# A change to a kernel

A Trainium2 kernel in Tile. Each change is traced through the code before it is run; then its result is given, and at the end why.

## The inputs

The reference program's inputs, by name, type and shape:

~~~text
x: float32 [4, 256, 256]
fside_BxSxS_0: float32 [4, 256, 256]
cond_512: float32 [4, 64]
L0_cond_w: float32 [256]
L0_cond_u: float32 [256]
L0_attn_w_qkv: float32 [256, 8192]
L0_attn_w_z: float32 [256, 4096]
L0_attn_w_b: float32 [256, 32]
L0_attn_w_a: float32 [256, 32]
L0_attn_conv_w: float32 [8192, 4]
L0_attn_dt_bias: float32 [32]
L0_attn_a_log: float32 [32]
L0_attn_norm_w: float32 [128]
L0_attn_w_out: float32 [4096, 256]
L0_cond2_w: float32 [256]
L0_cond2_u: float32 [256]
L0_ffn_gate_w: float32 [64, 256]
L0_ffn_gate_bias: float32 [64]
L0_ffn_w1: float32 [64, 64, 256]
L0_ffn_w2: float32 [64, 256, 64]
L0_ffn_shared_up: float32 [256, 256]
L0_ffn_shared_down: float32 [256, 256]
L1_cond_w: float32 [256]
L1_cond_u: float32 [256]
L1_attn_W_in: float32 [1024, 256]
L1_attn_conv_w: float32 [512, 512]
L1_attn_W_x: float32 [160, 512]
L1_attn_W_dt: float32 [512, 128]
L1_attn_b_dt: float32 [512]
L1_attn_D: float32 [512]
L1_attn_W_out: float32 [256, 512]
L1_cond2_w: float32 [256]
L1_cond2_u: float32 [256]
L1_ffn_w_router: float32 [256, 8]
L1_ffn_w_fc: float32 [8, 256, 256]
L1_ffn_w_proj: float32 [8, 256, 256]
~~~

## The kernel

This version passes the check below. Parts that the changes do not touch are left out, as marked.

~~~python
from contextlib import ExitStack
import numpy as np
import concourse.bass as bass
import concourse.tile as tile
from concourse import mybir
from concourse._compat import with_exitstack
F32 = mybir.dt.float32
AF = mybir.ActivationFunctionType
ALU = mybir.AluOpType
AX = mybir.AxisListType
PSUM = bass.MemoryType.PSUM
P = 128
B, T, C = 4, 256, 256
NTOK = B * T
NH = 16
BIG = 3.0e38
KM, LT, IDENT, SL = range(4)
def _constants():
    r = np.arange(P)[:, None]
    c = np.arange(P)[None, :]
    m = np.zeros((P, 4, P), np.float32)
    m[:, KM] = -1.0 * (r < c)
    m[:, LT] = r <= c
    m[:, IDENT] = r == c
    m[:, SL] = r > c
    return m
def _rows_of_eye():
    eye = np.eye(32, dtype=np.float32).reshape(16, 2, 32).swapaxes(0, 1)
    return np.ascontiguousarray(np.tile(eye, (P // 2, 1, 1)).reshape(P, 512))
def _lower8():
    g = np.arange(8)
    m = (g[None, :] < g[:, None]).astype(np.float32)
    return np.ascontiguousarray(np.broadcast_to(m[None], (P, 8, 8)))
def _rows(a, n=P):
    k = a.shape[0] // n
    return np.ascontiguousarray(a.reshape(k, n, *a.shape[1:]).swapaxes(0, 1))
def _halves(a):
    return np.ascontiguousarray(a.reshape(P, 2, 2, NTOK // 2).transpose(2, 0, 1, 3))
def _all(a):
    return np.ascontiguousarray(np.broadcast_to(a[None], (P, *a.shape)))
# ... lines 41 to 60 left out
    wo = i["L0_attn_w_out"].reshape(NH, 2, P, C)
# ... lines 62 to 84 left out
def _over(ap, axis, n):
    ap = ap.unsqueeze(axis)
    shape = list(ap.shape)
    shape[axis] = n
    return ap.to_broadcast(shape)
class Ordered:
    def __init__(self, tc, engine):
        self._tc, self._engine = tc, engine
    def __getattr__(self, name):
        f = getattr(self._engine, name)
        def call(*a, **k):
            return self._tc.keep_in_program_order(f(*a, **k))
        return call
class Engines:
    def __init__(self, tc):
        for name in ("tensor", "vector", "scalar", "gpsimd", "sync"):
            setattr(self, name, Ordered(tc, getattr(tc.nc, name)))
class Buf:
    def __init__(self, tape, pool, shape, tag, name, bufs, tile=None):
        self.pool, self.shape, self.tag, self.name, self.bufs = pool, shape, tag, name, bufs
        self.tile, self.history, self.left = tile, [], 0
        if bufs is not None:
            self.slots = tape.slots.setdefault(tag, Slots(bufs))
            self.turn = self.slots.made
            self.slots.made += 1
    def __call__(self):
        if self.tile is None:
            self.tile = self.pool.tile(
                self.shape, F32, name=self.name, tag=self.tag, bufs=self.bufs
            )
        return self.tile
class Slots:
    def __init__(self, bufs):
        self.free, self.made, self.turn, self.in_turn = [0.0] * bufs, 0, 0, True
class Op:
    __slots__ = (
        "engine cost late emit before after waits bufs new port table due start ready order"
    ).split()
class Tape:
    ENGINES = ("PE", "DVE", "ACT", "POOL", "SP")
    HOP = 0.2
    def __init__(self):
        self.ops, self.slots = [], {}
    def op(self, engine, cost, emit, r=(), w=(), port=False, table=None, due=None, late=0.0):
        o = Op()
        o.engine, o.cost, o.emit, o.late, o.table, o.due = engine, cost, emit, late, table, due
        o.port = port or engine == "POOL"
        o.before, o.after, o.bufs, o.new = set(), [], [], []
        o.order = n = len(self.ops)
        for accesses, write in ((r, False), (w, True)):
            for at in accesses:
                buf, parts = at if isinstance(at, tuple) else (at, None)
                for other, its, wrote in buf.history:
                    if (write or wrote) and (parts is None or its is None or parts & its):
                        o.before.add(other)
                if write and parts is None:
                    buf.history.clear()
                buf.history.append((n, parts, write))
                if buf.bufs is not None and buf not in o.bufs:
                    o.bufs.append(buf)
                    buf.left += 1
                    if buf.left == 1:
                        o.new.append(buf)
        o.before.discard(n)
        for i in o.before:
            self.ops[i].after.append(n)
        o.waits, o.ready = len(o.before), 0.0
        self.ops.append(o)
    def hop(self, a, b):
        return a.late + (self.HOP if a.engine != b.engine else 0.0)
    def urgency(self):
        latest = [0.0] * len(self.ops)
        for o in reversed(self.ops):
            ends = [latest[i] - self.hop(o, self.ops[i]) for i in o.after]
            if o.due is not None:
                ends.append(o.due)
            latest[o.order] = min(ends) - o.cost
        return latest
    def place(self, o):
        t = 0.0
        for buf in o.new:
            slots = buf.slots
            if not slots.free or (slots.in_turn and slots.turn != buf.turn):
                return None
            t = max(t, min(slots.free))
        return t
    def run(self):
        latest = self.urgency()
        free = dict.fromkeys(self.ENGINES, 0.0)
        port, table = 0.0, None
        waiting = {e: [] for e in self.ENGINES}
        for o in self.ops:
            if not o.waits:
                waiting[o.engine].append(o)
        todo = len(self.ops)
        while todo:
            best = None
            for e, ops in waiting.items():
                starts = []
                for o in ops:
                    place = self.place(o)
                    if place is not None:
                        at = max(free[e], o.ready, place, port if o.port else 0.0)
                        starts.append((at, o))
                if not starts:
                    continue
                first = min(at for at, _ in starts) + 0.05
                if best is not None and first >= best[0] + 0.05:
                    continue
                most = min(
                    (
                        latest[o.order]
                        + (SWITCH if o.table not in (None, table) else 0.0),
                        o.order,
                        at,
                    )
                    for at, o in starts
                    if at <= first
                )
                best = (most[2], self.ops[most[1]])
            if best is None:
                raise RuntimeError("no operation can start")
            at, o = best
            todo -= 1
            waiting[o.engine].remove(o)
            o.start, end = at, at + o.cost
            if o.table not in (None, table):
                table = o.table
                end += LOAD
            free[o.engine] = end
            if o.port:
                port = max(port, end)
            for buf in o.new:
                buf.slots.free.remove(min(buf.slots.free))
                buf.slots.turn += 1
            for buf in o.bufs:
                buf.left -= 1
                if not buf.left:
                    buf.slots.free.append(end + o.late + self.HOP)
            for i in o.after:
                other = self.ops[i]
                other.waits -= 1
                other.ready = max(other.ready, end + self.hop(o, other))
                if not other.waits:
                    waiting[other.engine].append(other)
        for o in sorted(self.ops, key=lambda o: (o.start, o.order)):
            o.emit()
class Now:
    def __init__(self):
        self.slots = {}
    def op(self, engine, cost, emit, *_, **__):
        emit()
SWITCH, LOAD = 6.0, 1.3
UNIT = 40.0
def _mm(n, count=1):
    return count * {512: 0.86, 256: 0.43, 128: 0.222, 64: 0.17, 32: 0.08}[n]
def _act(n):
    return 0.2 + 0.00078 * n
def _dve(n):
    return 0.16 + 0.00104 * n
def _pool(n):
    return 0.1 + 0.0023 * n
def _quarter(i, n=32):
    return slice(n * i, n * i + n)
class Group:
    def __init__(self, p, s, g):
        self.p, self.tag = p, f"{s}_{g}"
        self.units = [Unit(p, s, 2 * g + i, self, i) for i in range(2)]
        self.X = self.buf([P, 16, P], "X", 3)
        self.Tc = self.buf([P, 16, 32], "Tc", 2)
        self.T64 = p.T64[g % 2]
        self.due = (s * NH // 2 + g + 1) * 2 * UNIT
    def buf(self, shape, tag, bufs, pool=None):
        return self.p.buf(pool or self.p.up, shape, tag, self.tag, bufs)
    def declare(self):
        for u in self.units:
            u.products()
        self.small_inverses()
        for u in self.units:
            u.values()
            u.inverse()
            u.outputs()
        for u in self.units:
            u.normed()
        self.project()
    def small_inverses(self):
        p = self.p
        e, op = p.e, p.tape.op
        R = self.buf([P, 32, 32], "Rt", 1)
        for m in range(4):
            def emit(m=m):
                at = _quarter(m)
                block = self.X()[at, :, at].rearrange("p q i -> p i q")
                e.vector.transpose(R()[at], _over(block, 3, 2))
            op("DVE", _dve(1024), emit, [self.X], [(R, {m})])
        X = self.buf([P, 16, 32], "xs", 1, p.psum)
        op(
# ... lines 282 to 286 left out
        )
        for j in range(31):
            c, i = j // 2 + 1, 31 - j
            prod = self.buf([P, 136], "prod", 2)
            def emit(j=j, c=c, i=i, prod=prod):
                part = prod()[:, : c * i].rearrange("p (c i) -> p c i", i=i)
                e.vector.tensor_tensor(
                    part,
                    X()[:, :c, j : j + 1].to_broadcast([P, c, i]),
                    _over(R()[:, j + 1 :, j], 1, c),
                    ALU.mult,
                )
                to = X()[:, :c, j + 1 :]
                e.vector.tensor_tensor(to, to, part, ALU.add)
            op("DVE", 2 * _dve(c * i), emit, [R], [X, prod])
        Xc = self.buf([P, 16, 32], "Xc", 1)
        op(
# ... lines 304 to 337 left out
    def project(self):
        p, s = self.p, self.units[0].s
        e, op = p.e, p.tape.op
        for cc in range(2):
            ps = p.ps(f"wo{cc}_{self.tag}")
            def emit(cc=cc, ps=ps):
                for i, u in enumerate(self.units):
                    for v in range(2):
                        e.tensor.matmul(
                            ps(),
                            u.wo()[:, v, cc * P : cc * P + P],
                            u.oT()[:, v, :],
                            start=i == 0 and v == 0,
                            stop=i == 1 and v == 1,
                        )
            op("PE", _mm(512, 4), emit, [x for u in self.units for x in (u.wo, u.oT)], [ps])
            def add(cc=cc, ps=ps):
                to = p.xT[s][:, cc, :]
                e.vector.tensor_tensor(to, to, ps(), ALU.add)
            op("DVE", _dve(512), add, [ps], [(p.xTb[s], {cc})], due=self.due)
class Unit:
    def __init__(self, p, s, h, group, place):
        self.p, self.s, self.h, self.group, self.place = p, s, h, group, place
        self.tag = f"{h}_{s}"
    def buf(self, shape, tag, bufs, pool=None, name=None):
        return self.p.buf(pool or self.p.up, shape, tag, f"{name or ''}{self.tag}", bufs)
    def load(self, name, bufs=2):
        p = self.p
        to = self.buf([P, 2, 256], name, bufs)
        p.tape.op(
            "SP",
            0.1,
            lambda: p.e.sync.dma_start(out=to(), in_=p.t[name][self.h]),
            [],
            [to],
            late=3.0,
        )
        return to
    def four(self, x, n):
        return x[self.s][:, n, 2 * self.h : 2 * self.h + 2, :].rearrange("p v b -> p (v b)")
    def problems(self, ps, lhsT, rhs, transpose=False):
        e = self.p.e
        for q in range(4):
            o = ps()[:, q * P : q * P + P]
            if transpose:
                e.tensor.transpose(o, lhsT(q), rhs(q))
            else:
                e.tensor.matmul(o, lhsT(q), rhs(q), start=True, stop=True)
    def convolved(self, w, at, ci, name):
        p, s = self.p, self.s
        e, op = p.e, p.tape.op
        ps = p.ps(f"cv{name}_{self.tag}")
        acc = self.buf([P, 2, T], "acc", 3, name=name)
        def product():
            for k in range(2):
                e.tensor.matmul(
                    ps(),
                    w()[:, k, at * P : at * P + P],
                    p.act[s][:, k, :],
                    start=k == 0,
                    stop=k == 1,
                )
        def psv():
            return ps().rearrange("p (b t) -> p b t", b=2)
        op("PE", _mm(512, 2), product, [w, p.actb[s]], [ps])
        op(
            "ACT",
            0.69,
            lambda: e.scalar.activation(acc(), psv(), AF.Copy, scale=p.convw[:, ci, 3:4]),
            [ps],
            [acc],
        )
        for d in (1, 2, 3):
            def tap(d=d):
                to = acc()[:, :, d:]
                e.vector.scalar_tensor_tensor(
                    to,
                    psv()[:, :, : T - d],
                    p.convw[:, ci, 3 - d : 4 - d],
                    to,
                    ALU.mult,
                    ALU.add,
                )
            op("DVE", 0.74, tap, [ps], [acc])
        return acc
    def products(self):
        p, s, h = self.p, self.s, self.h
        e, op = p.e, p.tape.op
        ident = p.const(IDENT)
        gate = p.gateb[s]
        w = self.load("wqk")
        kq = self.kq = [self.buf([P, 2, 2, P], "kq0", 2), self.buf([P, 2, 2, P], "kq1", 4)]
        for j, at in ((1, 0), (0, 1)):
            acc = self.convolved(w, at, at * NH + h, "qk"[j == 0])
            for n in range(2):
                def emit(n=n, j=j, acc=acc):
                    e.scalar.activation(
                        kq[n]()[:, :, j, :], acc()[:, :, n * P : n * P + P], AF.Silu
                    )
                op("ACT", _act(256), emit, [acc], [(kq[n], {j})], table="silu")
        kqm = []
        for n in range(2):
            ps = p.ps(f"gram{n}_{self.tag}")
            m = self.buf([P, 2, 2, P], "kqm", 2, name=n)
            kqm.append(m)
            def gram(n=n, ps=ps):
                for b in range(2):
                    e.tensor.matmul(
                        ps()[:, b * 256 : b * 256 + 256],
                        kq[n]()[:, b, 0, :],
                        kq[n]()[:, b].rearrange("p j d -> p (j d)"),
                        start=True,
                        stop=True,
                    )
            op("PE", _mm(256, 2), gram, [kq[n]], [ps])
            def masked(m=m, ps=ps):
                e.vector.tensor_tensor(
                    m().rearrange("p j b d -> p b j d"),
                    ps().rearrange("p (b j d) -> p b j d", b=2, j=2),
                    _over(p.consts[:, KM : LT + 1, :], 1, 2),
                    ALU.mult,
                )
            op("DVE", _dve(512), masked, [ps], [m])
        sums = self.buf([P, 2, 4], "sums", 2)
        junk = self.buf([P, P], "junk", 1)
        self.k_tok = self.buf([P, 2, P], "k_tok", 4)
        for j in range(2):
            ps = p.ps(f"kt{j}_{self.tag}")
            def turn(j=j, ps=ps):
                for n in range(2):
                    for b in range(2):
                        at = (2 * n + b) * P
                        e.tensor.transpose(ps()[:, at : at + P], kq[n]()[:, b, j, :], ident)
            op("PE", 0.44, turn, [(kq[0], {j}), (kq[1], {j})], [ps])
            if j == 0:
                def keep(ps=ps):
                    e.scalar.copy(
                        self.k_tok(), ps()[:, :256].rearrange("p (b d) -> p b d", b=2)
                    )
                op("ACT", _act(256), keep, [ps], [self.k_tok])
            def squares(j=j, ps=ps):
                for q in range(4):
                    e.scalar.activation(
                        junk(),
                        ps()[:, q * P : q * P + P],
                        AF.Square,
                        accum_out=sums()[:, j, q : q + 1],
                    )
            op("ACT", 1.95, squares, [ps], [junk, (sums, {j})])
        k2, ki = self.buf([P, 4], "k2", 2), self.buf([P, 2, 2], "ki", 2)
        c = self.c = self.buf([P, 2, 2, 2], "c", 4)
        self.kn, self.eo, self.dc = (self.buf([P, 4], x, 4) for x in ("kn", "eo", "dc"))
        tt = e.gpsimd.tensor_tensor
        op(
            "POOL",
            0.15,
            lambda: tt(k2(), sums()[:, 0, :], p.eps[:, 0, :], ALU.add),
            [(sums, {0})],
            [k2],
        )
        op(
            "DVE",
            0.18,
            lambda: e.vector.reciprocal(ki().rearrange("p n b -> p (n b)"), k2()),
            [k2],
            [ki],
        )
        def weights():
            tt(c(), p.beta[s][:, :, 2 * h : 2 * h + 2, :], _over(ki(), 2, 2), ALU.mult)
        op("POOL", 0.2, weights, [ki, gate], [c])
        op(
# ... lines 509 to 516 left out
            [c, gate],
            [self.dc],
        )
        op(
            "POOL",
            1.05,
            lambda: tt(self.kn(), k2(), p.half[:, :4], ALU.pow),
            [k2],
            [self.kn],
        )
        def small():
            tt(self.eo(), sums()[:, 1, :], p.eps[:, 0, :], ALU.add)
            tt(self.eo(), self.eo(), p.eps[:, 1, :], ALU.mult)
        op("POOL", 0.3, small, [(sums, {1})], [self.eo])
        self.attnT = {}
        for n in range(2):
            slg, dec = self.buf([P, 4, P], "slg", 1, name=n), self.buf([P, 4, P], "dec", 1, name=n)
            at = self.attnT[n] = self.buf([P, 4, P], "attnT", 7, name=n)
            ps = p.ps(f"dec{n}_{self.tag}")
            def steps(n=n, slg=slg):
                tt(slg(), _over(p.const(SL), 1, 4), _over(self.four(p.g, n), 2, P), ALU.mult)
            op("POOL", 1.05, steps, [gate], [slg])
            op(
                "PE",
                _mm(128, 4),
                lambda ps=ps, slg=slg: self.problems(
                    ps, lambda q: slg()[:, q, :], lambda q: p.const(LT)
                ),
                [slg],
                [ps],
            )
# ... lines 548 to 556 left out
            )
            def weighted(n=n, dec=dec):
                w = c()[:, n].rearrange("p v b -> p (v b)")
                tt(dec(), dec(), _over(w, 2, P), ALU.mult)
            op("POOL", 1.06, weighted, [c], [dec])
            for j in range(2):
                def masked(n=n, j=j, dec=dec, at=at):
                    to = self.rows(n) if j == 0 else at()
                    tt(
                        to.rearrange("p (v b) d -> p v b d", v=2),
                        dec().rearrange("p (v b) d -> p v b d", v=2),
                        _over(kqm[n]()[:, j], 1, 2),
                        ALU.mult,
                    )
                out = (self.group.X, self.parts(n)) if j == 0 else at
                op("POOL", 1.28, masked, [dec, kqm[n]], [out])
    BLOCKS = [(0, 0), (1, 1), (2, 2), (3, 3), (0, 1), (2, 3), (0, 2)]
    def parts(self, *ns, blocks=None):
        return {(self.place, n, *b) for n in ns or (0, 1) for b in blocks or self.BLOCKS}
    def rows(self, n):
        at = 8 * self.place + 4 * n
        return self.group.X()[:, at : at + 4, :]
    def values(self):
        p, h = self.p, self.h
        e, op = p.e, p.tape.op
        w = self.load("wv")
        self.vo = self.buf([P, 2, 2, 2, P], "vo", 3)
        for v in range(2):
            acc = self.convolved(w, v, 2 * NH + 2 * h + v, f"v{v}")
            op(
                "ACT",
                _act(512),
                lambda acc=acc: e.scalar.activation(acc(), acc(), AF.Silu),
                [],
                [acc],
                table="silu",
            )
            ps = p.ps(f"vt{v}_{self.tag}")
            def turn(acc=acc, ps=ps):
                for n in range(2):
                    for b in range(2):
                        at = (2 * n + b) * P
                        e.tensor.transpose(
                            ps()[:, at : at + P], acc()[:, b, n * P : n * P + P], p.const(IDENT)
                        )
            op("PE", 0.44, turn, [acc], [ps])
            def scaled(v=v, ps=ps):
                norms = self.kn().rearrange("p (n b) -> p n b", n=2).unsqueeze(3)
                e.vector.tensor_tensor(
                    self.vo()[:, :, v],
                    ps().rearrange("p (n b d) -> p n b d", n=2, b=2),
                    norms.to_broadcast([P, 2, 2, P]),
                    ALU.mult,
                )
            op("DVE", _dve(512), scaled, [ps, self.kn], [(self.vo, {(0, v), (1, v)})])
    def inverse(self):
        p, group = self.p, self.group
        e, op = p.e, p.tape.op
        at = slice(8 * self.place, 8 * self.place + 8)
        T64 = group.T64[0][:, at, :]
        def X(i, j):
            return group.X()[_quarter(i), at, _quarter(j)]
        def product(out, i, lhsT, rhs, n=32):
            for q in range(8):
                e.tensor.matmul(
                    out[_quarter(i, n), q * n : q * n + n],
                    lhsT[:, q, :],
                    rhs[:, q, :],
                    start=True,
                    stop=True,
                )
        def got(ps, i, n=32):
            return ps()[_quarter(i, n), : 8 * n].rearrange("p (q d) -> p q d", d=n)
# ... lines 630 to 632 left out
        }
        def evict(engine, n, to, ps, i, size, w):
            cost, copy = copies[engine]
            op(engine, cost(n), lambda: copy(to(), got(ps, i, size)), [ps], [w])
        U = self.buf([P, 8, 32], "U", 2)
# ... lines 638 to 691 left out
    def outputs(self):
        p, s = self.p, self.s
        e, op = p.e, p.tape.op
        vo, kq, gate = self.vo, self.kq[1], p.gateb[s]
        wz = self.load("wz")
        cost = _mm(128, 4)
        def v3(ps):
            return ps().rearrange("p (q d) -> p q d", d=P)
        def vob(n):
            return vo()[:, n].rearrange("p v b d -> p (v b) d")
        def vop(n):
            return (vo, {(n, 0), (n, 1)})
        def four(tag, bufs, name=None):
            return self.buf([P, 4, P], tag, bufs, name=name)
        def product(name, lhsT, rhs, r):
            ps = p.ps(f"{name}_{self.tag}")
            op("PE", cost, lambda: self.problems(ps, lhsT, rhs), r, [ps])
            return ps
        def copied(to, ps, w):
            op("ACT", _act(512), lambda: e.scalar.copy(to(), v3(ps)), [ps], [w])
        def new_values(n, rhs, r):
            ps = product(
                f"vn{n}",
                lambda q: self.rows(n)[:, q, :],
                lambda q: rhs()[:, q, :],
                [(self.group.X, self.parts(n)), r],
            )
            vn = four("vn", 2, n)
            copied(vn, ps, vn)
            return vn
        kd = self.buf([P, 2, 2, P], "kd", 1)
        def decayed():
            w = self.dc().rearrange("p (v b) -> p v b", v=2).unsqueeze(3)
            e.gpsimd.tensor_tensor(
                kd(), _over(self.k_tok(), 1, 2), w.to_broadcast([P, 2, 2, P]), ALU.mult
            )
# ... lines 728 to 747 left out
        rest = four("rest", 1)
        def without(ps=ps):
            negated = self.four(p.eGn, 1)
            for q in range(4):
                e.vector.scalar_tensor_tensor(
                    rest()[:, q, :],
                    ps()[:, q * P : q * P + P],
                    negated[:, q : q + 1],
                    vob(1)[:, q, :],
                    ALU.mult,
                    ALU.add,
                )
# ... lines 760 to 767 left out
        def grown(ps=ps):
            e.vector.tensor_tensor(qs(), v3(ps), _over(self.four(p.eG, 1), 2, P), ALU.mult)
# ... lines 770 to 773 left out
            def gated(n=n, ps=ps):
                for b in range(2):
                    for k in range(2):
                        e.tensor.matmul(
                            ps()[:, b * 256 : b * 256 + 256],
                            p.tokens(4 * s + 2 * b + n)[:, k, :],
                            wz()[:, k, :],
                            start=k == 0,
                            stop=k == 1,
                        )
            op("PE", _mm(256, 4), gated, [wz, p.actb[s]], [ps])
            def silu(n=n, ps=ps):
                e.scalar.activation(
                    zs()[:, n].rearrange("p v b d -> p b v d"),
                    ps().rearrange("p (b v d) -> p b v d", b=2, v=2),
                    AF.Silu,
                )
            op("ACT", _act(512), silu, [ps], [(zs, {n})], table="silu")
        vn1 = new_values(1, rest, rest)
        ps = product(
            "at1",
            lambda q: self.attnT[1]()[:, q, :],
            lambda q: vn1()[:, q, :],
            [self.attnT[1], vn1],
        )
        op(
# ... lines 800 to 805 left out
    def normed(self):
        p = self.p
        e, op = p.e, p.tape.op
        vo, zs = self.vo, self.zs
        tt = e.gpsimd.tensor_tensor
        junk = self.buf([P, P], "junk", 1, name="o")
        for n in range(2):
            part = (vo, {(n, 0), (n, 1)})
            rs = self.buf([P, 2, 2], "rs", 2, name=n)
            def o(n=n):
                return vo()[:, n].rearrange("p v b d -> p (v b) d")
            def flat(rs=rs):
                return rs().rearrange("p v b -> p (v b)")
            def squares(o=o, flat=flat):
                for q in range(4):
                    e.scalar.activation(
                        junk(), o()[:, q, :], AF.Square, accum_out=flat()[:, q : q + 1]
                    )
            op("ACT", 1.95, squares, [part], [junk, rs])
            def root(n=n, rs=rs, flat=flat):
                tt(rs(), rs(), _over(self.eo()[:, 2 * n : 2 * n + 2], 1, 2), ALU.add)
                tt(flat(), flat(), p.neghalf[:, :4], ALU.pow)
            op("POOL", 1.2, root, [self.eo], [rs])
            op(
                "POOL",
# ... lines 831 to 845 left out
        for v in range(2):
            ps = p.ps(f"ot{v}_{self.tag}")
            def turn(v=v, ps=ps):
                for b in range(2):
                    for n in range(2):
                        at = (2 * b + n) * P
                        e.tensor.transpose(
                            ps()[:, at : at + P], vo()[:, n, v, b, :], p.const(IDENT)
                        )
            op("PE", 0.44, turn, [(vo, {(0, v), (1, v)})], [ps])
            op(
                "ACT",
# ... lines 858 to 861 left out
                [ps],
                [(self.oT, {v})],
            )
        self.wo = self.load("wo", 3)
class Program:
    def __init__(self, ctx, tc, t):
        self.ctx, self.tc, self.nc, self.t = ctx, tc, tc.nc, t
        nc = self.nc
        keep = self.keep = ctx.enter_context(tc.tile_pool(name="keep", bufs=1))
        def load(name, engine=None):
            src = t[name]
            to = keep.tile(list(src.shape), F32, name=f"sb_{name}", tag=name)
            (engine or nc.sync).dma_start(out=to, in_=src)
            return to
        def loaded(name, half, engine):
            shape = list(t[name].shape[1:])
            to = keep.tile(shape, F32, name=f"sb_{name}{half}", tag=f"{name}{half}")
            engine.dma_start(out=to, in_=t[name][half])
            return to
        self.cond = load("cond", nc.scalar)
        self.wu = load("wu", nc.scalar)
        self.fT = [loaded("fT", 0, nc.sync)]
        self.xT = [loaded("xT", 0, nc.scalar)]
        self.wba = load("wba", nc.scalar)
        self.dta = load("dta", nc.scalar)
        self.consts = load("consts")
        self.convw = load("convw")
        self.normw = load("normw", nc.scalar)
        self.eye = load("eye", nc.scalar)
        self.fT.append(loaded("fT", 1, nc.sync))
        self.xT.append(loaded("xT", 1, nc.scalar))
        self.act = {}
        self.neghalf = keep.tile([P, 8], F32, name="neghalf", tag="neghalf")
        nc.vector.memset(self.neghalf, -0.5)
        self.half = keep.tile([P, 8], F32, name="half", tag="half")
        nc.vector.memset(self.half, 0.5)
        self.eps = keep.tile([P, 2, 4], F32, name="eps", tag="eps")
        nc.vector.memset(self.eps[:, 0, :], 1e-6)
        nc.vector.memset(self.eps[:, 1, :], 1e-6 * P * P)
        nc.vector.tensor_scalar_mul(self.normw, self.normw, float(P) ** 0.5)
        self.T64 = [keep.tile([64, 16, 64], F32, name=f"T64{i}", tag=f"T64{i}") for i in range(2)]
        for to in self.T64:
            nc.gpsimd.memset(to, 0.0)
        self.tape = Tape()
        self.e = Engines(tc)
        self.T64 = [(to, self.stays(f"T64{i}")) for i, to in enumerate(self.T64)]
        self.xTb, self.actb, self.gateb = (
            [self.stays(f"{n}{s}") for s in range(2)] for n in ("xT", "act", "gates")
        )
        self.ratio_pool = ctx.enter_context(tc.tile_pool(name="ratio", bufs=4))
        self.scr = ctx.enter_context(tc.tile_pool(name="scr", bufs=1))
        self.ratios = {}
        self.cond_scalars()
    def buf(self, pool, shape, tag, name, bufs):
        return Buf(self.tape, pool, shape, tag, f"{tag}_{name}", bufs)
    def stays(self, name):
        return Buf(self.tape, None, None, None, name, None)
    def ps(self, name):
        ps = Buf(self.tape, self.psum, [P, 512], "ps", f"ps_{name}", 7)
        ps.slots.in_turn = False
        return ps
    def const(self, at):
        return self.consts[:, at, :]
    def cond_scalars(self):
        nc, keep = self.nc, self.keep
        tf = keep.tile([P, B], F32, name="tf", tag="tf")
        nc.vector.tensor_reduce(tf, self.cond, AX.X, ALU.add)
        nc.scalar.activation(tf, tf, AF.Sigmoid)
        tfd = keep.tile([P, B], F32, name="tfd", tag="tfd")
        nc.vector.tensor_scalar(tfd, tf, 0.5, 0.5, ALU.mult, ALU.add)
        self.tfo = keep.tile([P, B], F32, name="tfo", tag="tfo")
        nc.vector.tensor_scalar(self.tfo, tf, 0.2, 0.8, ALU.mult, ALU.add)
        ew = keep.tile([P, 4, 2], F32, name="ew", tag="ew")
        nc.scalar.activation(ew, self.wu[:, :, 0, :], AF.Exp)
        nc.scalar.activation(ew, ew, AF.Exp, scale=-1.0)
        self.decay = keep.tile([P, 4, 2, B], F32, name="decay", tag="decay")
# ... lines 938 to 940 left out
    def ratio_piece(self, c, cc, b, tape=None):
        s, at = b // 2, b % 2 * T
# ... lines 943 to 953 left out
        f = self.fT[s][:, cc, at : at + T]
        def new(n):
            return Buf(tape, self.scr, [P, T], n, f"{n}_{c}_{cc}_{b}", 1)
        ek, ekv, euk, dv = new("ek"), new("ekv"), new("euk"), new("dv")
# ... lines 958 to 1016 left out
    def ratio_pieces(self, c, halves=(0, 1)):
        return [(c, cc, 2 * s + b) for s in halves for b in range(2) for cc in range(2)]
# ... lines 1019 to 1027 left out
            def sigmoid(cc=cc, sig=sig):
                e.scalar.activation(sig(), self.xT[s][:, cc, :], AF.Sigmoid)
            def product(cc=cc, sig=sig):
                act = self.act[s] = ratio()
                e.vector.tensor_tensor(act[:, cc, :], act[:, cc, :], sig(), ALU.mult)
            tape.op("ACT", 0.6, sigmoid, [(self.xTb[s], {cc})], [sig], table="sigmoid")
            tape.op("DVE", 1.0, product, [sig], [ratio, self.actb[s]], port=True)
    def tokens(self, t):
        return self.act[t // 4][:, :, t % 4 * P : t % 4 * P + P]
    def gates(self, s):
# ... lines 1038 to 1041 left out
        def flat(x):
            return x.rearrange("p n h b -> p (n h b)")
        def new(name):
            return keep.tile(shape, F32, name=f"{name}{s}", tag=f"{name}{s}")
# ... lines 1046 to 1049 left out
        def psv():
            return ps()[:, :256].rearrange("p (t w h) -> p t w h", w=2, h=32)
        def logits():
            for t in range(4):
                for k in range(2):
                    e.tensor.matmul(
                        ps()[:, t * 64 : t * 64 + 64],
                        self.tokens(4 * s + t)[:, k, :],
                        self.wba[:, k, :],
                        start=k == 0,
                        stop=k == 1,
                    )
# ... lines 1062 to 1064 left out
        def sigmoid():
            for t in range(4):
                act(self.beta[s][:, t % 2, :, t // 2], psv()[:, t, 0, :], AF.Sigmoid)
        def shifted():
            for t in range(4):
                v.tensor_tensor(y[:, t % 2, :, t // 2], psv()[:, t, 1, :], dt, ALU.add)
# ... lines 1071 to 1076 left out
        na = keep.tile([P, 32], F32, name=f"na{s}", tag=f"na{s}")
        def first():
            v.scalar_tensor_tensor(ee(), yf, -1.0, yf, ALU.mult, ALU.min)
        def second():
            v.tensor_scalar_add(w(), ee(), 1.0)
            v.tensor_scalar_sub(d(), w(), 1.0)
            v.tensor_scalar(z(), d(), 0.0, None, ALU.is_equal)
            v.tensor_tensor(d(), d(), z(), ALU.add)
            v.reciprocal(d(), d())
        def third():
            v.tensor_tensor(w(), w(), d(), ALU.mult)
            v.tensor_tensor(w(), w(), z(), ALU.add)
            v.tensor_tensor(w(), w(), ee(), ALU.mult)
            v.scalar_tensor_tensor(w(), yf, 0.0, w(), ALU.max, ALU.add)
            v.tensor_scalar_mul(na, na, -1.0)
            v.tensor_tensor(
                yf.rearrange("p (n h b) -> p n h b", h=32, b=2),
                w().rearrange("p (n h b) -> p n h b", h=32, b=2),
                na[:, None, :, None].to_broadcast([P, 2, 32, 2]),
                ALU.mult,
            )
# ... lines 1098 to 1105 left out
        sums = self.ps(f"decay{s}")
        def summed():
            e.tensor.matmul(sums()[:, :128], self.const(LT), yf, start=True, stop=True)
            e.tensor.matmul(sums()[:, 128:256], self.const(SL), yf, start=True, stop=True)
        tape.op("PE", 0.45, summed, [gate], [sums])
        def decays():
            act(flat(self.eG[s]), sums()[:, :128], AF.Exp)
            act(flat(self.decE[s]), sums()[:, 128:256], AF.Exp)
# ... lines 1114 to 1122 left out
    def attention(self):
        tc = self.tc
        self.g, self.beta, self.eG, self.decE, self.eGn = {}, {}, {}, {}, {}
        with ExitStack() as es:
            self.psum = es.enter_context(tc.tile_pool(name="psum", bufs=1, space=PSUM))
            self.up = es.enter_context(tc.tile_pool(name="up", bufs=1))
# ... lines 1129 to 1137 left out
            self.tape.run()
    def linear(self, ps, wT, at, rhs, start=True, stop=True):
        k_n = rhs.shape[1]
        for k in range(k_n):
            self.nc.tensor.matmul(
                ps,
                wT[:, k, at * P : at * P + P],
                rhs[:, k, :],
                start=start and k == 0,
                stop=stop and k == k_n - 1,
            )
    def ranks(self, pool, x, lower8):
        nc = self.nc
        gt = pool.tile([P, 8, 8, 8], F32, name="rk_gt", tag="rk_gt")
        eq = pool.tile([P, 8, 8, 8], F32, name="rk_eq", tag="rk_eq")
        rank = pool.tile([P, 8, 8], F32, name="rk", tag="rk")
        other, own = _over(x, 2, 8), _over(x, 3, 8)
        nc.vector.tensor_tensor(gt, other, own, ALU.is_gt)
        nc.vector.tensor_tensor(eq, other, own, ALU.is_equal)
        nc.vector.tensor_tensor(eq, eq, _over(lower8, 1, 8), ALU.mult)
        nc.vector.tensor_tensor(gt, gt, eq, ALU.add)
        nc.vector.tensor_reduce(rank, gt, AX.X, ALU.add)
        return rank
    def logits(self, pool, w, n):
        ps = pool.tile([P, 512], F32, name="logits", tag="tr")
        for t in range(8):
            for k in range(2):
                self.nc.tensor.matmul(
                    ps[:, t * n : t * n + n],
                    self.tokens(t)[:, k, :],
                    w[:, k, :],
                    start=k == 0,
                    stop=k == 1,
                )
        return ps[:, : 8 * n].rearrange("p (t e) -> p t e", e=n)
    def by_expert(self, psp, pool, w, n):
        nc = self.nc
        wT = pool.tile([n, NTOK], F32, name="wT", tag="wT")
        for half in range(2):
            ps = psp.tile([P, 512], F32, name=f"wT_ps{half}", tag="tr")
            for t in range(4):
                nc.tensor.transpose(
                    ps[:n, t * P : t * P + P], w[:, half * 4 + t, :], self.const(IDENT)
                )
            nc.scalar.copy(wT[:, half * 512 : half * 512 + 512], ps[:n, :])
        return wT
    def add_to_x(self, acc):
        for (cc, half), ps in acc.items():
            to = self.xT[half][:, cc, :]
            self.nc.vector.tensor_tensor(to, to, ps, ALU.add)
    def weighted_square(self, pool, ps, wb, name):
        nc = self.nc
        r = pool.tile([P, 512], F32, name=f"r_{name}", tag="r")
        nc.scalar.activation(r, ps, AF.Relu)
        hw = pool.tile([P, 512], F32, name=f"hw_{name}", tag="hw")
        if wb is None:
            nc.gpsimd.tensor_tensor(hw, r, r, ALU.mult)
        else:
            nc.vector.tensor_tensor(hw, r, wb, ALU.mult)
            nc.gpsimd.tensor_tensor(hw, hw, r, ALU.mult)
        return hw
    def experts64(self, between):
        nc, tc, t = self.nc, self.tc, self.t
        with ExitStack() as es:
            fp = es.enter_context(tc.tile_pool(name="fp", bufs=1))
            wp = es.enter_context(tc.tile_pool(name="fw", bufs=3))
            hp = es.enter_context(tc.tile_pool(name="fh", bufs=4))
            accp = es.enter_context(tc.tile_pool(name="facc", bufs=1, space=PSUM))
            psp = es.enter_context(tc.tile_pool(name="fps", bufs=2, space=PSUM))
            def load(name):
                to = fp.tile(list(t[name].shape), F32, name=f"sb_{name}", tag=name)
                nc.sync.dma_start(out=to, in_=t[name])
                return to
            gateT, gateb, lower8 = load("gateT"), load("gateb"), load("lower8")
            supT, sdnT = load("supT"), load("sdnT")
            def new(name, shape=(P, 8, 64)):
                return fp.tile(list(shape), F32, name=name, tag=name)
# ... lines 1215 to 1249 left out
            acc = {
                (cc, half): accp.tile([P, 512], F32, name=f"acc{cc}{half}", tag=f"acc{cc}{half}")
# ... lines 1252 to 1254 left out
            for m in range(2):
                for half in range(2):
                    ps = psp.tile([P, 512], F32, name=f"hs{m}{half}", tag="h")
# ... lines 1258 to 1267 left out
            for q in range(8):
                w12 = wp.tile([P, 4, 2, C], F32, name=f"w12_{q}", tag="w12")
                nc.sync.dma_start(out=w12, in_=t["w12"][q])
                for j in range(4):
                    pair = 4 * q + j
                    w1 = w12[:, j, 0, :].rearrange("p (k m) -> p k m", k=2)
                    pick = hp.tile([64, P], F32, name=f"pick{pair}", tag="pick")
# ... lines 1275 to 1278 left out
                    for half in range(2):
                        cols = slice(half * 512, half * 512 + 512)
                        name = f"{pair}{half}"
                        ps = psp.tile([P, 512], F32, name=f"h{name}", tag="h")
                        self.linear(ps, w1, 0, self.act[half])
                        wb = psp.tile([P, 512], F32, name=f"wb{name}", tag="tr")
# ... lines 1285 to 1297 left out
    def gated_mix(self):
        nc, tc, t = self.nc, self.tc, self.t
        with ExitStack() as es:
            wp = es.enter_context(tc.tile_pool(name="gm", bufs=1))
            psp = es.enter_context(tc.tile_pool(name="gmps", bufs=4, space=PSUM))
            def load(name):
                to = wp.tile(list(t[name].shape), F32, name=f"sb_{name}", tag=name)
                nc.sync.dma_start(out=to, in_=t[name])
                return to
            winT, mixT, woutT, dskip = (load(n) for n in ("winT", "mixT", "woutT", "dskip"))
            xi = wp.tile([P, 4, NTOK], F32, name="xi", tag="xi")
            zs = wp.tile([P, 4, NTOK], F32, name="zsl1", tag="zsl1")
            for m in range(8):
                for half in range(2):
                    cols = slice(half * 512, half * 512 + 512)
                    ps = psp.tile([P, 512], F32, name=f"in{m}{half}", tag="ps")
# ... lines 1314 to 1318 left out
            for half in range(2):
                cols = slice(half * 512, half * 512 + 512)
                for m in range(4):
                    ps = psp.tile([P, 512], F32, name=f"mix{m}{half}", tag="ps")
# ... lines 1323 to 1327 left out
                for cc in range(2):
                    ps = psp.tile([P, 512], F32, name=f"out{cc}{half}", tag="ps")
                    self.linear(ps, woutT, cc, zs[:, :, cols])
                    self.add_to_x({(cc, half): ps})
    def experts8(self):
        nc, tc, t = self.nc, self.tc, self.t
        with ExitStack() as es:
            fp = es.enter_context(tc.tile_pool(name="ep", bufs=1))
            wp = es.enter_context(tc.tile_pool(name="ew", bufs=3))
            hp = es.enter_context(tc.tile_pool(name="eh", bufs=4))
            accp = es.enter_context(tc.tile_pool(name="eacc", bufs=1, space=PSUM))
            psp = es.enter_context(tc.tile_pool(name="eps", bufs=2, space=PSUM))
            router = fp.tile([P, 2, 8], F32, name="sb_router", tag="router")
            nc.sync.dma_start(out=router, in_=t["router"])
            lower8 = fp.tile([P, 8, 8], F32, name="lower8", tag="lower8")
            nc.sync.dma_start(out=lower8, in_=t["lower8"])
            lg = fp.tile([P, 8, 8], F32, name="lg", tag="lg")
# ... lines 1345 to 1347 left out
            m8 = fp.tile([P, 8], F32, name="m8", tag="m8")
# ... lines 1349 to 1356 left out
            acc = {
                (cc, half): accp.tile([P, 512], F32, name=f"eacc{cc}{half}", tag=f"acc{cc}{half}")
# ... lines 1359 to 1361 left out
            for e in range(8):
                w = wp.tile([P, 2, 2, C], F32, name=f"fcpj{e}", tag="fcpj")
                nc.sync.dma_start(out=w, in_=t["fcpj"][e])
                pick = self.consts[:8, IDENT, e : e + 1].to_broadcast([8, P])
                for half in range(2):
                    cols = slice(half * 512, half * 512 + 512)
                    wb = psp.tile([P, 512], F32, name=f"ewb{e}{half}", tag="tr")
                    nc.tensor.matmul(wb, pick, wT[:, cols], start=True, stop=True)
                    for m in range(2):
                        name = f"e{e}{half}{m}"
                        ps = psp.tile([P, 512], F32, name=f"h{name}", tag="h")
# ... lines 1373 to 1383 left out
    def spread(self, c, at, step, halves=(0, 1)):
        out = {}
        for n, piece in enumerate(self.ratio_pieces(c, halves)):
            out.setdefault(at + n * step, []).append(lambda p=piece: self.ratio_piece(*p))
        return out
# ... lines 1389 to 1403 left out
def kernel(**inputs):
# ... lines 1405 to 1408 left out
    t = {
        k: nc.dram_tensor(f"in_{k}", a.shape, mybir.dt.from_np(a.dtype), kind="ExternalInput").ap()
        for k, a in arrays.items()
    }
    out = nc.dram_tensor("out_x", (P, 2, NTOK), F32, kind="ExternalOutput").ap()
# ... lines 1414 to 1419 left out
~~~

## The check

Each version is built for the chip and then run in the instruction-level simulator with its race detector on. The run must end, and the outputs must be finite and agree with the reference within bounds. A version can fail by a data race, a semaphore race, a deadlock, NaN or inf, wrong values, a read of memory that it has not written, or a refusal by the build. The simulator fills memory that was never written with NaN and refuses most reads of bytes that still belong to an earlier tile. Tile gives a tile its slot at its first write; tiles of one tag take their slots in the order in which the code first writes them, while other ready work may be reordered; a deadlock over slots is found when the kernel is built. The race detector takes semaphore waits and drains, with what follows from them, as order. Queue order serves between TensorE's matmuls and transposes, except in the row-tile case below; on another engine it does not order a compute instruction's write after an earlier compute instruction's read, whatever the distance. It also counts as data races, when nothing orders them, two engines on one PSUM bank and 32-partition quadrant, reads included; two matmuls from different row tiles of one tiling mode into one bank and quadrant; and two Pool instructions in which different Q7 cores both read or both write the same 16 partitions, the cores being counted from each operand's start partition. A wait on an engine's compute instruction covers its earlier compute instructions. Most reads of SBUF or PSUM bytes last written under another tensor's name are refused, padding included.

## Change 1, to the kernel above

~~~diff
--- before.py
+++ after.py
@@ -148,7 +148,7 @@
         o.before.discard(n)
         for i in o.before:
             self.ops[i].after.append(n)
-        o.waits, o.ready = len(o.before), 0.0
+        o.waits, o.ready, o.start = len(o.before), 0.0, None
         self.ops.append(o)
     def hop(self, a, b):
         return a.late + (self.HOP if a.engine != b.engine else 0.0)
@@ -163,13 +163,19 @@
     def place(self, o):
         t = 0.0
         for buf in o.new:
-            slots = buf.slots
-            if not slots.free or (slots.in_turn and slots.turn != buf.turn):
+            slots, spare = buf.slots, 0
+            if slots.in_turn:
+                if slots.turn != buf.turn:
+                    return None
+            else:
+                spare = int(min((self.latest[o.order] - self.base) / SPARE, 2.0))
+            if len(slots.free) <= spare:
                 return None
-            t = max(t, min(slots.free))
+            t = max(t, sorted(slots.free)[spare])
         return t
     def run(self):
-        latest = self.urgency()
+        latest = self.latest = self.urgency()
+        rest = sorted(range(len(latest)), key=latest.__getitem__, reverse=True)
         free = dict.fromkeys(self.ENGINES, 0.0)
         port, table = 0.0, None
         waiting = {e: [] for e in self.ENGINES}
@@ -179,6 +185,9 @@
         todo = len(self.ops)
         while todo:
             best = None
+            while self.ops[rest[-1]].start is not None:
+                rest.pop()
+            self.base = latest[rest[-1]]
             for e, ops in waiting.items():
                 starts = []
                 for o in ops:
@@ -234,7 +243,7 @@
         self.slots = {}
     def op(self, engine, cost, emit, *_, **__):
         emit()
-SWITCH, LOAD = 6.0, 1.3
+SWITCH, LOAD, SPARE = 6.0, 1.3, 40.0
 UNIT = 40.0
 def _mm(n, count=1):
     return count * {512: 0.86, 256: 0.43, 128: 0.222, 64: 0.17, 32: 0.08}[n]
@@ -250,7 +259,7 @@
     def __init__(self, p, s, g):
         self.p, self.tag = p, f"{s}_{g}"
         self.units = [Unit(p, s, 2 * g + i, self, i) for i in range(2)]
-        self.X = self.buf([P, 16, P], "X", 3)
+        self.X = self.buf([P, 16, P], "X", 2)
         self.Tc = self.buf([P, 16, 32], "Tc", 2)
         self.T64 = p.T64[g % 2]
         self.due = (s * NH // 2 + g + 1) * 2 * UNIT
@@ -287,7 +296,7 @@
         )
         for j in range(31):
             c, i = j // 2 + 1, 31 - j
-            prod = self.buf([P, 136], "prod", 2)
+            prod = self.buf([P, 136], "prod", 3)
             def emit(j=j, c=c, i=i, prod=prod):
                 part = prod()[:, : c * i].rearrange("p (c i) -> p c i", i=i)
                 e.vector.tensor_tensor(
@@ -387,7 +396,7 @@
         p, s = self.p, self.s
         e, op = p.e, p.tape.op
         ps = p.ps(f"cv{name}_{self.tag}")
-        acc = self.buf([P, 2, T], "acc", 3, name=name)
+        acc = self.buf([P, 2, T], "acc", 4, name=name)
         def product():
             for k in range(2):
                 e.tensor.matmul(
@@ -426,7 +435,7 @@
         ident = p.const(IDENT)
         gate = p.gateb[s]
         w = self.load("wqk")
-        kq = self.kq = [self.buf([P, 2, 2, P], "kq0", 2), self.buf([P, 2, 2, P], "kq1", 4)]
+        kq = self.kq = [self.buf([P, 2, 2, P], "kq0", 2), self.buf([P, 2, 2, P], "kq1", 3)]
         for j, at in ((1, 0), (0, 1)):
             acc = self.convolved(w, at, at * NH + h, "qk"[j == 0])
             for n in range(2):
@@ -438,7 +447,7 @@
         kqm = []
         for n in range(2):
             ps = p.ps(f"gram{n}_{self.tag}")
-            m = self.buf([P, 2, 2, P], "kqm", 2, name=n)
+            m = self.buf([P, 2, 2, P], "kqm", 4, name=n)
             kqm.append(m)
             def gram(n=n, ps=ps):
                 for b in range(2):
@@ -458,8 +467,8 @@
                     ALU.mult,
                 )
             op("DVE", _dve(512), masked, [ps], [m])
-        sums = self.buf([P, 2, 4], "sums", 2)
-        junk = self.buf([P, P], "junk", 1)
+        sums = self.buf([P, 2, 4], "sums", 3)
+        junk = self.buf([P, P], "junk", 2)
         self.k_tok = self.buf([P, 2, P], "k_tok", 4)
         for j in range(2):
             ps = p.ps(f"kt{j}_{self.tag}")
@@ -484,9 +493,9 @@
                         accum_out=sums()[:, j, q : q + 1],
                     )
             op("ACT", 1.95, squares, [ps], [junk, (sums, {j})])
-        k2, ki = self.buf([P, 4], "k2", 2), self.buf([P, 2, 2], "ki", 2)
-        c = self.c = self.buf([P, 2, 2, 2], "c", 4)
-        self.kn, self.eo, self.dc = (self.buf([P, 4], x, 4) for x in ("kn", "eo", "dc"))
+        k2, ki = self.buf([P, 4], "k2", 3), self.buf([P, 2, 2], "ki", 3)
+        c = self.c = self.buf([P, 2, 2, 2], "c", 5)
+        self.kn, self.eo, self.dc = (self.buf([P, 4], x, 5) for x in ("kn", "eo", "dc"))
         tt = e.gpsimd.tensor_tensor
         op(
             "POOL",
@@ -530,8 +539,8 @@
         op("POOL", 0.3, small, [(sums, {1})], [self.eo])
         self.attnT = {}
         for n in range(2):
-            slg, dec = self.buf([P, 4, P], "slg", 1, name=n), self.buf([P, 4, P], "dec", 1, name=n)
-            at = self.attnT[n] = self.buf([P, 4, P], "attnT", 7, name=n)
+            slg, dec = self.buf([P, 4, P], "slg", 1, name=n), self.buf([P, 4, P], "dec", 2, name=n)
+            at = self.attnT[n] = self.buf([P, 4, P], "attnT", 6, name=n)
             ps = p.ps(f"dec{n}_{self.tag}")
             def steps(n=n, slg=slg):
                 tt(slg(), _over(p.const(SL), 1, 4), _over(self.four(p.g, n), 2, P), ALU.mult)
@@ -580,7 +589,7 @@
         p, h = self.p, self.h
         e, op = p.e, p.tape.op
         w = self.load("wv")
-        self.vo = self.buf([P, 2, 2, 2, P], "vo", 3)
+        self.vo = self.buf([P, 2, 2, 2, P], "vo", 2)
         for v in range(2):
             acc = self.convolved(w, v, 2 * NH + 2 * h + v, f"v{v}")
             op(
@@ -808,10 +817,10 @@
         e, op = p.e, p.tape.op
         vo, zs = self.vo, self.zs
         tt = e.gpsimd.tensor_tensor
-        junk = self.buf([P, P], "junk", 1, name="o")
+        junk = self.buf([P, P], "junk", 2, name="o")
         for n in range(2):
             part = (vo, {(n, 0), (n, 1)})
-            rs = self.buf([P, 2, 2], "rs", 2, name=n)
+            rs = self.buf([P, 2, 2], "rs", 3, name=n)
             def o(n=n):
                 return vo()[:, n].rearrange("p v b d -> p (v b) d")
             def flat(rs=rs):
@@ -862,7 +871,7 @@
                 [ps],
                 [(self.oT, {v})],
             )
-        self.wo = self.load("wo", 3)
+        self.wo = self.load("wo")
 class Program:
     def __init__(self, ctx, tc, t):
         self.ctx, self.tc, self.nc, self.t = ctx, tc, tc.nc, t
~~~

### Trace

1. The diff, in order.
 - `op` sets `o.start` to `None`.
 - `place` splits: in-turn tags keep the turn test, while the PSUM tag `ps` (7 slots) must leave `spare` of 0 to 2 slots.
 - `run` stores `self.latest`, builds `rest`, and sets `self.base` each trip. `SPARE = 40.0` is added.
 - Counts that fall: X 3→2, kq1 4→3, attnT 7→6, vo 3→2, wo 3→2.
 - Counts that rise: prod 2→3, acc 3→4, kqm 2→4, sums 2→3, junk 1→2 at both sites, k2 and ki 2→3, c, kn, eo and dc 4→5, dec 1→2, rs 2→3.
 - No instruction, operand, shape, index or semaphore is touched.

2. New names. `start` is already in `Op.__slots__`, so the assignment is legal. `SPARE` is a module name read only inside `place`, which runs after the module has loaded. `self.latest` is set on the first line of `run`, and `self.base` is set before the first `place` in each trip.

3. Can `rest[-1]` fail on an empty list? `rest` holds every index, smallest `latest` at the end. The pop runs only while `self.ops[rest[-1]].start is not None`. Inside `while todo` at least one op has start `None`, so the loop stops at it. A first op with start 0.0 is not `None`, so the test is right for it too.

4. Can `spare` be negative or index past the list? `base` is the least `latest` among unscheduled ops, and `place` is called on unscheduled ops only, so the difference is at least 0. At a difference of 0 spare is 0; at 60 it is int(1.5) = 1; at 200 it is 2. `if len(slots.free) <= spare: return None` precedes `sorted(slots.free)[spare]`. For an in-turn tag with no free slot, 0 <= 0 returns `None`, as before.

5. Does the slot booked match the time chosen? `run` removes `min(buf.slots.free)`, while the start is at least the value at index `spare`, which is no earlier. So the start follows the release of the slot taken. Emission sorts by start, so the PSUM tile is first written after the former holder's last access has been emitted. `Ordered` keeps the emitted order on each engine.

6. Can the reserve itself leave nothing able to start? The op with the least `latest` has no unscheduled predecessor: `latest[pred] <= latest[op] - hop - cost`, and costs are positive. It is therefore waiting on its engine, and its spare is 0. Ops more than 40 away need 2 free slots, ops more than 80 away need 3. Far work can thus fill at most 6 or 5 of the 7 slots when it takes one, which leaves room for urgent work. An urgent op held by an in-turn tag is a further case, taken next.

7. Do the lowered counts hold one group in declaration order? `declare` runs products of two units, `small_inverses`, then values, inverse and outputs per unit, then normed for both, then `project`.
 - X: 1 per group, 2 slots.
 - kq1: 2 units, 3 slots.
 - attnT: 2 units times 2 chunks = 4, 6 slots.
 - vo: 2, and both live until normed; 2 slots, exactly enough.
 - wo: `project` reads both; 2 slots, exactly enough.
 Each group fits alone, and the next group's tiles come later in turn. In declaration order every tag can be served. Lines inside inverse and outputs are left out, and `attention`, which fixes the order of declaration across groups, is partly left out.

8. Is a slot claimed only through its first declared op? `if buf.left == 1: o.new.append(buf)` marks that op alone. `scaled` for v=0 writes vo parts {(0,0),(1,0)} and for v=1 {(0,1),(1,1)}; these are disjoint, so v=1 has no edge from v=0 and its `o.new` lacks vo. If v=0 is held for a slot, v=1 could be emitted first and would make the first write. Tile would then hold DVE until an older vo is released. If that release needs a later DVE op, a cycle results. With 2 slots the blocking point moves from the next group's second unit to its first.

9. The same question for kq1: for n=1 the silu of j=1 claims it, and j=0 is unclaimed. With 3 slots the second unit of the next group needs the release of the first unit of this group. Holding needs that work to run while this group is still before its outputs. In `run` the least `latest` is taken among starts within 0.05, and groups are due `2 * UNIT` = 80 apart, so older work wins whenever both are ready. An idle engine can still run the newer op. The printed code does not exclude the inversion; whether the timetable meets it needs omitted ops and costs. It stays possible, not shown.

10. X with `dec` at 2: chunk 1's `masked` can now have its own `dec` while chunk 0's waits for X. Reaching `weighted` needs `c`, which needs sums, which need `turn`, which reads kq[1]. For group g+2 that kq1 slot comes from group g's second unit, already in its outputs. Then squares (1.95), the Pool add, the reciprocal, weights and `weighted` still precede `masked`, while group g's more urgent remainder releases X. The interval favours X being free.

11. Extra copies and aliasing. Both `junk` sites now say 2, so `setdefault` and the tile call agree. The other raised counts appear at one printed site each. Only rotation changes; Tile tracks each tile's accesses and generates the waits, so no same-engine reuse goes unordered. `accum_out=sums()` still writes the fresh tile before the Pool reads it.

12. Space per partition. Falls: X 8192, kq1 2048, attnT 2048, vo 4096, wo 2048, in all 18432 bytes. Rises: prod 544, acc 2048, kqm 4096, junk 512, dec 2048, in all 9248, plus the small tiles, well under 1 KiB even if each is padded. The pool `up` shrinks. PSUM stays at 8 tiles of one 2 KiB bank, 7 `ps` and one `xs`; the Trainium skill's PSUM page gives 8 banks per partition.

13. Values. Reordering respects `before` edges built from the same read and write lists. Accumulating matmuls for one output stay inside one emit, with `start` on the first, so moving whole ops does not split a group. A DVE add into `xT` still follows its own PSUM product.

14. Weighing. No printed line gives a race, an unwritten read or a space refusal. The one open risk is a slot cycle through an unclaimed partial write to vo or kq1 (steps 8 and 9), which would be a deadlock at build; it depends on the timetable, and older work has priority. The riskiest new access is the next group's first vo write with 2 slots, closed for the claiming op by `slots.turn != buf.turn` and the free-slot test. The forecast is a pass, with deadlock as the main alternative.

Verdict before the run: it passes the check (chance of passing: 62 in 100).

### Result

The version deadlocked.

~~~text
DeadlockException: Deadlock detected!
Tile wv_4_0_1215 (needed by I-1216, InstDMACopy from kernel.py::96) is waiting for a slot of tag 'wv' of pool 'up' (bufs=2); all of that tag's slots are held by wv_2_0_370, wv_3_0_395.
Tile kd_1_0_978 (needed by I-979, InstTensorTensor from kernel.py::96) is waiting for a slot of tag 'kd' of pool 'up' (bufs=1); all of that tag's slots are held by kd_0_0_541.
Tile kq1_3_0_928 (needed by I-929, InstActivation from kernel.py::96) is waiting for a slot of tag 'kq1' of pool 'up' (bufs=3); all of that tag's slots are held by kq1_0_0_388, kq1_1_0_393, kq1_2_0_915.
If the tiles on a line above must be live at the same time, raise bufs= for their tag or give some of them another tag.
  line 1423, in kernel: with tile.TileContext(nc) as tc:
~~~

## Trying a fix

Step 9 found it: `kq1_3_0_928` is the second unit of the next group, and its three slots are still held by `kq1_0_0_388`, `kq1_1_0_393` and `kq1_2_0_915`. Only an unclaimed silu could emit I-929 then. Steps 8 and 9 share one cure: order every access after the claiming op.

~~~diff
--- before.py
+++ after.py
@@ -145,5 +145,8 @@
                     buf.left += 1
                     if buf.left == 1:
+                        buf.first = n
                         o.new.append(buf)
+                    else:
+                        o.before.add(buf.first)
         o.before.discard(n)
         for i in o.before:
~~~

Each later access now starts after the op that takes the slot, so no silu, `scaled` or `masked` op writes a tile first while the timetable thinks it unplaced. The edges point to earlier ops and cannot cycle; counts and space stay. The timetable shifts, and ops kept waiting hold their `ps` slots longer, so "no operation can start" is the main risk, limited by `spare`. A fault in left-out lines remains possible. Chance of passing: 80 in 100.

The patched version passed the check.

The pass bears out the repair for the check; the patched version was not run on a chip. It cures the fault with more order than needed: a later writer of a disjoint part now waits for the end of the claiming op, although a booked slot would be enough. It gives up the overlap or swapped order of such writers. `place` and `run` could instead test and book every unplaced buffer in `o.bufs`, whichever op starts first.

## Why change 1 failed

Tile gives a slot at a tile's first write, whichever operation makes it; the stated check says so. The tape books one only for the first declared access, by `if buf.left == 1:`, and `place` tests only `o.new`. The original kernel had the same flaw; its fourth `kq1` slot gave the next group's second unit a place, and beyond that only its timetable protected it.

On a chip. The build stops while the instructions are being ordered, so no program exists and nothing reaches a chip.

The trace in hindsight. Step 8 found the mechanism and step 9 carried it to `kq1`, with the right arithmetic. Step 9 then leaned on "older work wins whenever both are ready". Priority is compared only among operations that `place` admits, and there the unclaimed j=0 write always passes the slot test. An idle ACT can take it while its j=1 sibling is refused. With one slot fewer, that should have outweighed a guess about timing.

Step 10 asked whether X would be free and leaned on timing: `out = (self.group.X, self.parts(n))` gives disjoint parts there too, so later `masked` operations had no slot test for X either. Step 14 closed the risk "for the claiming op", which leaves the other writer open. Step 6 speaks of the tape's own books and does not ask whether Tile's slots agree with them.

To carry over. When a slot count falls in a scheduler that books slots itself, check that every operation able to make a tile's first write is either tested for the slot or ordered after the one that is. Disjoint partial writes give no edge between them, and unless another buffer orders them they can start in either order.
